# A change to a kernel

A Trainium2 kernel in raw Bass. Each change is traced through the code before it is run; then its result is given, and at the end why.

## The inputs

From the reference program:

~~~python
kernel_name = 'mk_vit_tower_cls_d1_tok_img768_r4_b87bd7'
~~~

The reference program's inputs, by name, type and shape:

~~~text
x: float32 [16, 3, 96, 96]
cls_tok: float32 [1, 1, 192]
L0_tok_W: float32 [3840, 192]
L0_tok_b: float32 [192]
L0_tok_gamma: float32 [192]
L0_tok_beta: float32 [192]
L0_attn_w_qkv: float32 [192, 576]
L0_attn_b_qkv: float32 [576]
L0_attn_w_l: float32 [12, 12]
L0_attn_b_l: float32 [12]
L0_attn_w_w: float32 [12, 12]
L0_attn_b_w: float32 [12]
L0_attn_w_proj: float32 [192, 192]
L0_attn_b_proj: float32 [192]
L0_ffn_router_w: float32 [8, 192]
L0_ffn_w1: float32 [8, 512, 192]
L0_ffn_w2: float32 [8, 192, 512]
~~~

## The kernel

This version passes the check below. Parts that the changes do not touch are left out, as marked.

~~~python
from contextlib import ExitStack
import concourse.bass as bass
from concourse import mybir
F32 = mybir.dt.float32
U32 = mybir.dt.uint32
I32 = mybir.dt.int32
ALU = mybir.AluOpType
ACT = mybir.ActivationFunctionType
AX = mybir.AxisListType
P = 128
IMAGES = 16
SIDE = 96
PATCH = 16
GRID = SIDE // PATCH
TOK = GRID * GRID + 1
T = IMAGES * TOK
TILES = -(-T // P)
TP = TILES * P
TAIL = T - (TILES - 1) * P
C = 192
HC = C // 2
HEADS = 12
DH = C // HEADS
SCALE = DH ** -0.5
EXPERTS = 8
INNER = 512
IC = INNER // P
TOPK = 2
FIRST = 0
ROUTED = range(1, EXPERTS)
SLOTS = (TOPK * T - len(ROUTED)) // P + len(ROUTED)
REGION = TILES * P
SPARE = len(ROUTED) * REGION
NEVER = 2 * SPARE
NOROW = SPARE + P
FILL = 9
EARLY = (TILES - 2) * P
REST = T - EARLY
WIN = PATCH + 2
KIN = 3 * WIN * WIN
KC = -(-(KIN + 1) // P)
SHIFTS = 5
LEAD = 2
CHUNK_ORDER = tuple(range(KC))
# ... lines 45 to 53 left out
OFFSETS = ((1, 1), (2, 2), (2, 0), (0, 2), (0, 0))
PLACES = window_places()
PLANES = tuple(max(len(p[3]) for p in PLACES[P * k:P * k + P]) for k in range(KC))
CHUNK_W = tuple(n * C + LEAD * P for n in PLANES)
CHUNK_AT = tuple(sum(CHUNK_W[:k]) for k in range(KC + 1))
PAIRS = IMAGES // 2
GM = HEADS * TOK
GQ = HEADS // 3
CHK = 3 * TOK
EPS = 1e-5
STEP = 0.1
QH = 310
CW = C + 1
NOID = 4 * TP
RING = 4
VWS = 3
PART = 2
EMB_BANKS = (0, 1, 2, 3, 3)
TILE_AFTER = {((P * (i + 1) - 1) // TOK if i < TILES - 1 else IMAGES - 1) // 2: i for i in range(TILES)}
def build(nc, patches, pixels, gamma, base, ident, w_in, mix_l, bias_l, mix_w, bias_w,
          w_out, router, consts, w1, w2, out):
    with ExitStack() as ctx:
        def sb(name, shape, dt=F32):
            return ctx.enter_context(nc.sbuf_tensor(name, shape, dt))
        def sem(name):
            return ctx.enter_context(nc.semaphore(name))
        ps = ctx.enter_context(nc.psum_tensor("ps", [P, 8, 512], F32))
# ... lines 81 to 84 left out
        def part(size):
            taken[0] += size
            assert taken[0] <= 2 * IMAGES * GM
            return early[:, taken[0] - size:taken[0]]
# ... lines 89 to 94 left out
        xrows = nc.dram_tensor("xrows", (NOROW, CW), F32, kind="Internal").ap()
        vrows = nc.dram_tensor("vrows", (T, C), F32, kind="Internal").ap()
        yrows = nc.dram_tensor("yrows", (TOPK * TP, C), F32, kind="Internal").ap()
# ... lines 98 to 112 left out
        earlier_token = cuts[0]
        steps = cuts[1].rearrange("p (e i) -> p e i", e=EXPERTS)
        upto_expert = cuts[2].rearrange("p (e f) -> p e f", e=EXPERTS)
        slot_no, first_row, spare_row, region, iot = cuts[3:8]
# ... lines 117 to 126 left out
        ones = sb("ones", [P, P])
# ... lines 128 to 151 left out
        top = sb("top", [P, TILES, 8])
        tid = sb("tid", [P, TILES, 8], U32)
        r1 = sb("r1", [P, TILES])
        r2 = sb("r2", [P, TILES])
        oh = sb("oh", [P, 2, TILES, EXPERTS])
        om = sb("om", [P, TILES, EXPERTS])
        before = sb("before", [P, TILES + 1, EXPERTS])
        ge5 = sb("ge5", [1, EXPERTS, TILES])
# ... lines 160 to 184 left out
        ld_wm = sem("ld_wm")
        ld_bl = sem("ld_bl")
        ld_rt = sem("ld_rt")
# ... lines 188 to 201 left out
        id_set = sem("id_set")
# ... lines 203 to 207 left out
        qk_ready = sem("qk_ready")
        ks_pair = sem("ks_pair")
        xs_ready = sem("xs_ready")
        vs_ps = sem("vs_ps")
        vb_ready = sem("vb_ready")
        counts_read = sem("counts_read")
        ks_act = sem("ks_act")
        s_done = sem("s_done")
        vn_ps = sem("vn_ps")
        vn_ready = sem("vn_ready")
# ... lines 218 to 228 left out
        ot_done = sem("ot_done")
# ... lines 230 to 238 left out
        cleared = sem("cleared")
        lg_ps = sem("lg_ps")
        lg_ready = sem("lg_ready")
        ex_ready = sem("ex_ready")
        pr_ready = sem("pr_ready")
        m_ready = sem("m_ready")
        rank_ps = sem("rank_ps")
        idx_ready = sem("idx_ready")
        rows_ready = sem("rows_ready")
        et_ready = sem("et_ready")
# ... lines 249 to 274 left out
            def pixels_in(i):
                sp.dma_start(later[:, i - LEAD, :, :].rearrange("p k t -> p (k t)"), pixels[i - LEAD]).then_inc(ld_p[i], 16)
# ... lines 277 to 352 left out
        def _(pool):
# ... lines 354 to 367 left out
            def second_norm(i):
                n = SPREADS.index((1, i)) + 1
                pool.wait_ge(spread_ready, n)
                root(n - 1, mv[:, i, 1:2], rs[:, i:i + 1], eps_in, rs_ready, n)
# ... lines 372 to 377 left out
            def values_here(j):
                pool.wait_ge(v_back[min(i for i in range(TILES) if WHOLE[i + 1] >= 2 * j + 2)], 96)
                if j >= VWS:
                    pool.wait_ge(pv_done, j - VWS + 1)
            def values_mixed(j, a):
                for q in range(0, GQ, PART):
                    nc.gpsimd.tensor_tensor(
                        vw[:, j % VWS, a, q:q + PART, :], v3[:, 2 * j + a, :].unsqueeze(1).to_broadcast([CHK, PART, C]),
                        wm[:, q:q + PART, :], ALU.mult).then_inc(vw_set, 1)
            def root2(i):
                pool.wait_ge(spread2_ready, i + 1)
                root(2 * TILES + i, mv[:, i, 1:2], r2s[:, i:i + 1], eps2_in, rs2_ready, i + 1)
            def second_row(i):
                pool.wait_ge(x2_ready, i + 1)
                nc.gpsimd.tensor_copy(xid[:, i, 1, 0:C], xid[:, i, 0, 0:C]).then_inc(row_made, 1)
            def scatter(i):
                n = P if i < TILES - 1 else TAIL
                pool.wait_ge(row_made, i + 1)
                pool.wait_ge(idx_ready, i + 1)
                for k in range(TOPK):
                    nc.gpsimd.indirect_dma_start(
                        out=xrows, out_offset=bass.IndirectOffsetOnAxis(ap=sidx[0:n, k, i:i + 1], axis=0),
                        in_=xid[0:n, i, k, :], in_offset=None, bounds_check=SPARE - 1, oob_is_err=False).then_inc(scattered, 16)
            pool.wait_ge(ld_wm, 48)
            values_here(0)
            values_mixed(0, 0)
# ... lines 404 to 410 left out
            second_norm(TILES - 1)
            pool.wait_ge(ld_rt, 64)
            nc.gpsimd.tensor_copy(xid[:, :, :, C:CW], ids).then_inc(id_set, 1)
            for j in range(PAIRS):
                if j + 2 < PAIRS:
                    values_here(j + 2)
                    values_mixed(j + 2, 0)
                    values_mixed(j + 2, 1)
                if j - 1 in TILE_AFTER:
                    root2(TILE_AFTER[j - 1])
                    second_row(TILE_AFTER[j - 1])
                if j - 3 in TILE_AFTER:
                    if TILE_AFTER[j - 3] == 0:
                        pool.wait_ge(cleared, 32)
                        pool.wait_ge(id_set, 1)
                    scatter(TILE_AFTER[j - 3])
            root2(TILES - 1)
            scatter(TILES - 3)
            second_row(TILES - 1)
            scatter(TILES - 2)
            scatter(TILES - 1)
            def slot_ids(t):
                pool.wait_ge(ld_g[t], 16)
                nc.gpsimd.tensor_copy(sid[:, t:t + 1], xg[:, t, C:CW]).then_inc(sid_ready, 1)
            slot_ids(0)
            for t in range(SLOTS):
                if t + 1 < SLOTS:
                    slot_ids(t + 1)
                pool.wait_ge(sid_ready, t + 1)
                pool.wait_ge(y_ready, t + 1)
                nc.gpsimd.indirect_dma_start(
                    out=yrows, out_offset=bass.IndirectOffsetOnAxis(ap=sid[:, t:t + 1], axis=0),
                    in_=yo[:, t % 4, :], in_offset=None, bounds_check=TOPK * TP - 1, oob_is_err=False).then_inc(y_out[t % 4], 16)
            for b in range(4):
                pool.wait_ge(y_out[b], 16 * len(range(b, SLOTS, 4)))
        @block.scalar
        def _(act):
# ... lines 448 to 451 left out
            def normal_t(i):
                act.wait_ge(xnt_ps, i + 1)
                nc.scalar.activation(xnt[0:HC, :, P * i:P * i + P], ps[0:HC, 5, 0:2 * P].rearrange("p (c t) -> p c t", c=2),
                                     ACT.Copy).then_inc(xnt_ready, 1)
            def values_out(i):
                act.wait_ge(vn_ps, i + 1)
                nc.scalar.activation(vn[:, i, :], ps[:, 7, 0:C], ACT.Copy).then_inc(vn_ready, 1)
            def queries_keys_out(i):
                act.wait_ge(qk_ps, i + 1)
                nc.scalar.activation(qk[0:HC, :, P * i:P * i + P], ps[0:HC, 6, :].rearrange("p (n t) -> p n t", n=4),
                                     ACT.Copy).then_inc(qk_ready, 1)
# ... lines 463 to 466 left out
            def tile_t(i):
                act.wait_ge(x2t_ps, i + 1)
                nc.scalar.activation(x2t[:, :, P * i:P * i + P], ps[0:HC, X2_BANKS[i], 0:2 * P].rearrange("p (c t) -> p c t", c=2),
                                     ACT.Copy).then_inc(x2t_ready, 1)
            def expo(j):
                act.wait_ge(sub_done, j + 1)
                nc.scalar.activation(prob[:, j % 2, :], prob[:, j % 2, :], ACT.Exp).then_inc(exp_done, 1)
            def natural(j):
                act.wait_ge(pv_done, j + 1)
                if j >= 1:
                    act.wait_ge(ot_ps, j)
                nc.scalar.activation(on[:, :], ps[:, 2, 0:C], ACT.Copy).then_inc(oh_ready, 1)
            def turned(j):
                act.wait_ge(pt_ps, j + 1)
                if j >= 2:
                    act.wait_ge(pv_done, j - 1)
                nc.scalar.activation(pt[:, j % 2, :, :], ps[0:CHK, 4 + j % 2, :].rearrange("p (c n) -> p c n", c=GQ),
                                     ACT.Copy).then_inc(pt_done, 1)
            def scale_some(lo, hi, c, a, z):
                for g in range(lo, hi):
                    scale_keys(c, g, a, z)
# ... lines 488 to 491 left out
            queries_keys_out(1)
            act.wait_ge(wl_scaled, 1)
            act.wait_ge(qk_ready, 2)
            scale_some(0, 6, 1, *PAIR_2)
            values_out(1)
# ... lines 497 to 501 left out
            queries_keys_out(2)
            act.wait_ge(qk_ready, 3)
            scale_some(0, 4, 0, *GROUP_B)
            values_out(2)
            scale_some(4, 9, 0, *GROUP_B)
            expo(2)
            natural(0)
            normal_t(3)
            scale_some(9, HEADS, 0, *GROUP_B)
            for j in range(1, PAIRS):
                turned(j)
                if j <= 2:
                    values_out(j + 2)
                if j - 2 in TILE_AFTER:
                    tile_t(TILE_AFTER[j - 2])
                if j == 3:
                    scale_some(6, HEADS, 1, *GROUP_C)
                if j + 2 < PAIRS:
                    expo(j + 2)
                if j <= 2:
                    queries_keys_out(j + 2)
                if j == 2:
                    act.wait_ge(qk_ready, TILES)
                    scale_some(0, 6, 1, *GROUP_C)
                natural(j)
                if j == 1:
                    normal_t(4)
            tile_t(TILES - 2)
            tile_t(TILES - 1)
            act.wait_ge(lg_ready, 1)
            nc.scalar.activation(pr[:, :, :], lg[:, :, :], ACT.Exp).then_inc(ex_ready, 1)
            def hidden(i):
                act.wait_ge(w1_done, i + 1)
                nc.scalar.activation(gt[:, i, 0:EARLY], ps[:, UP_BANKS[i], 0:EARLY], ACT.Silu).then_inc(g_done, 1)
            def hidden_rest(b):
                act.wait_ge(w1t_done, 2 * b + 2)
                nc.scalar.activation(gt[:, 2 * b:2 * b + 2, EARLY:T], ps[:, REST_BANKS[b], 0:2 * REST].rearrange("p (i t) -> p i t", i=2),
                                     ACT.Silu).then_inc(g_done, 1)
# ... lines 540 to 560 left out
        def _(dve):
            count = [0]
            def link(ins):
                count[0] += 1
                ins.then_inc(dchain, 1)
                dve.wait_ge(dchain, count[0])
# ... lines 567 to 578 left out
            def first(i):
                dve.wait_ge(tok_done, i + 1)
                link(nc.vector.bn_stats(st[:, i, :], ps[:, EMB_BANKS[i], 0:C]))
                nc.vector.bn_aggr(mu[:, i, :], st[:, i, :]).then_inc(spread_ready, 1)
                dve.wait_ge(spread_ready, SPREADS.index((0, i)) + 1)
                nc.vector.scalar_tensor_tensor(out=h[:, i, :], in0=ps[:, EMB_BANKS[i], 0:C], scalar=mu[:, i, 0:1], in1=gam[:, :],
                                               op0=ALU.subtract, op1=ALU.mult).then_inc(emb_read, 1)
            def second(i):
                dve.wait_ge(emb_read, i + 1)
                dve.wait_ge(rs_ready, SPREADS.index((0, i)) + 1)
                link(nc.vector.scalar_tensor_tensor(out=h[:, i, :], in0=h[:, i, :], scalar=re[:, i:i + 1], in1=bas[:, i, :],
                                                    op0=ALU.mult, op1=ALU.add))
                link(nc.vector.bn_stats(st[:, i, :], h[:, i, :]))
                nc.vector.bn_aggr(mv[:, i, :], st[:, i, :]).then_inc(spread_ready, 1)
            def third(i):
                dve.wait_ge(rs_ready, SPREADS.index((1, i)) + 1)
                nc.vector.tensor_scalar(xn[:, i, :], h[:, i, :], mv[:, i, 0:1], rs[:, i:i + 1],
                                        ALU.subtract, ALU.mult).then_inc(xn_ready, 1)
            def keys(j, c):
                dve.wait_ge(qk_ready, (74 * j + 73) // P + 1)
                nc.vector.tensor_tensor(
                    ks[0:HC, c, 2 * j:2 * j + 2, :].rearrange("p a (g m) -> p a g m", g=HEADS),
                    qk[0:HC, 2 + c, 2 * j * TOK:2 * (j + 1) * TOK].rearrange("p (a m) -> p a m", a=2).unsqueeze(2).to_broadcast([HC, 2, HEADS, TOK]),
                    wls[:, c, :].unsqueeze(1).unsqueeze(3).to_broadcast([HC, 2, HEADS, TOK]), ALU.mult).then_inc(ks_pair, 1)
            def value_sums(n):
                a, z = VSUM[n]
                dve.wait_ge(xnt_ready, (z * TOK - 1) // P + 1)
                for c in range(2):
                    rows = HC + 1 - c
                    nc.vector.reduce_sum(xsum[0:rows, c, a:z], xnt[0:rows, c, a * TOK:z * TOK].rearrange("p (b m) -> p b m", m=TOK), AX.X).then_inc(xs_ready, 1)
            def value_bias(n):
                a, z = VSUM[n]
                dve.wait_ge(vs_ps, n + 1)
                for c in range(2):
                    nc.vector.tensor_scalar(vb[:, c, a:z], ps[0:HC, 3, VS_AT + c * IMAGES + a:VS_AT + c * IMAGES + z], bw[:, c:c + 1], None, ALU.mult).then_inc(vb_ready, 1)
# ... lines 614 to 631 left out
            def soft_a(j):
                b = j % 2
                dve.wait_ge(s_done, j + 1)
                sc = ps[:, b, 0:GM].rearrange("p (g m) -> p g m", g=HEADS)
                link(nc.vector.reduce_max(mx[:, b, :], sc, AX.X))
                if j >= 2:
                    dve.wait_ge(pt_ps, j - 1)
                nc.vector.tensor_tensor(prob[:, b, :].rearrange("p (g m) -> p g m", g=HEADS), sc,
                                        mx[:, b, :].unsqueeze(2).to_broadcast([P, HEADS, TOK]), ALU.subtract).then_inc(sub_done, 1)
            def soft_b(j):
                b = j % 2
                dve.wait_ge(exp_done, j + 1)
                pb = prob[:, b, :].rearrange("p (g m) -> p g m", g=HEADS)
                link(nc.vector.reduce_sum(sm[:, b, :], pb, AX.X))
                shares = ps[:, b, GM:GM + HEADS]
                link(nc.vector.reciprocal(shares, sm[:, b, :]))
                nc.vector.tensor_tensor(pb, pb, shares.unsqueeze(2).to_broadcast([P, HEADS, TOK]), ALU.mult).then_inc(p_done, 1)
            def heads_out(j):
                dve.wait_ge(ot_ps, j + 1)
                dve.wait_ge(vb_ready, 2 if 2 * j + 2 <= VSUM[0][1] else 4)
                nc.vector.tensor_tensor(
                    ot[0:HC, :, 2 * j * TOK:2 * (j + 1) * TOK].rearrange("p c (a t) -> p c a t", a=2),
                    ps[0:HC, 6, 0:2 * P].rearrange("p (c a t) -> p c a t", c=2, a=2)[:, :, :, 0:TOK],
                    vb[:, :, 2 * j:2 * j + 2].unsqueeze(3).to_broadcast([HC, 2, 2, TOK]), ALU.add).then_inc(ot_done, 1)
            def norm2a(i):
                dve.wait_ge(pj_done, i + 1)
                nc.vector.tensor_tensor(h[:, i, :], h[:, i, :], ps[:, 3, 0:C], ALU.add).then_inc(h1_ready, 1)
                dve.wait_ge(h1_ready, i + 1)
                link(nc.vector.bn_stats(st[:, i, :], h[:, i, :]))
                nc.vector.bn_aggr(mv[:, i, :], st[:, i, :]).then_inc(spread2_ready, 1)
            def norm2b(i):
                dve.wait_ge(rs2_ready, i + 1)
                nc.vector.tensor_scalar(xid[:, i, 0, 0:C], h[:, i, :], mv[:, i, 0:1], r2s[:, i:i + 1],
                                        ALU.subtract, ALU.mult).then_inc(x2_ready, 1)
            def choose(i):
                dve.wait_ge(lg_ps, i + 1)
                scores = ps[:, 7, LOGITS + EXPERTS * i:LOGITS + EXPERTS * (i + 1)]
                link(nc.vector.max(top[:, i, :], scores))
                link(nc.vector.max_index(tid[:, i, :], top[:, i, :], scores))
                link(nc.vector.tensor_tensor(oh[:, :, i, :], iot.unsqueeze(1).to_broadcast([P, TOPK, EXPERTS]),
                                             tid[:, i, 0:TOPK].unsqueeze(2).to_broadcast([P, TOPK, EXPERTS]), ALU.is_equal))
                nc.vector.tensor_tensor(om[:, i, :], oh[:, 0, i, :], oh[:, 1, i, :], ALU.add).then_inc(m_ready, 1)
                if i < TILES - 1:
                    dve.wait_ge(m_ready, i + 1)
                    link(nc.vector.tensor_tensor(before[:, i + 1, :], before[:, i, :] if i else region, om[:, i, :], ALU.add))
            def place(i):
                dve.wait_ge(rank_ps, i + 1)
                link(nc.vector.tensor_tensor(
                    s4[:, :, i, :], oh[:, :, i, :],
                    ps[:, RANK_BANKS[i], 0:EXPERTS].unsqueeze(1).to_broadcast([P, TOPK, EXPERTS]), ALU.mult))
                link(nc.vector.reduce_sum(sl[:, :, i], s4[:, :, i, :], AX.X))
                nc.vector.tensor_copy(sidx[:, :, i], sl[:, :, i]).then_inc(idx_ready, 1)
            soft_a(0)
            keys(1, 1)
# ... lines 686 to 689 left out
            second(3)
            soft_b(1)
            third(3)
            first(4)
            dve.wait_ge(pads_set, 4)
            value_sums(0)
            keys(3, 1)
            soft_a(2)
            second(4)
            soft_b(2)
            third(4)
            dve.wait_ge(ld_wm, 48)
            for j in range(1, PAIRS):
                if j == 1:
                    value_bias(0)
                heads_out(j - 1)
                if j == 4:
                    value_bias(1)
                if j == 2:
                    keys(5, 0)
                if j + 2 < PAIRS:
                    soft_a(j + 2)
                if j == 3:
                    value_sums(1)
                if j - 1 in TILE_AFTER:
                    norm2a(TILE_AFTER[j - 1])
                if j - 3 in TILE_AFTER:
                    place(TILE_AFTER[j - 3])
                if j + 2 < PAIRS:
                    soft_b(j + 2)
                if j == 1:
                    keys(4, 1)
                if j == 2:
                    keys(5, 1)
                if j in (3, 4):
                    keys(j + 3, 0)
                if j - 1 in TILE_AFTER and j < PAIRS - 1:
                    norm2b(TILE_AFTER[j - 1])
                if j - 2 in TILE_AFTER and j < PAIRS - 1:
                    choose(TILE_AFTER[j - 2])
            heads_out(PAIRS - 1)
            choose(TILES - 3)
            norm2a(TILES - 1)
            norm2b(TILES - 2)
            place(TILES - 3)
            norm2b(TILES - 1)
            choose(TILES - 2)
            place(TILES - 2)
            choose(TILES - 1)
            place(TILES - 1)
            nc.vector.tensor_tensor(ge5[:, :, :], ps[0:1, RANK_BANKS[-1], COUNTS:COUNTS + EXPERTS].unsqueeze(2).to_broadcast([1, EXPERTS, TILES]),
                                    steps[0:1, :, :], ALU.is_gt).then_inc(counts_read, 1)
            nc.vector.tensor_tensor(lg[:, :, :], ps[:, 7, LOGITS:LOGITS + TILES * EXPERTS].rearrange("p (i e) -> p i e", e=EXPERTS),
                                    top[:, :, 0:1].to_broadcast([P, TILES, EXPERTS]), ALU.subtract).then_inc(lg_ready, 1)
            dve.wait_ge(counts_read, 1)
            link(nc.vector.reduce_sum(tl[:, :], ge5[:, :, :], AX.X))
            link(nc.vector.tensor_tensor(b8[:, :, :], tl[:, :].unsqueeze(1).to_broadcast([1, EXPERTS, EXPERTS]), upto_expert[0:1, :, :], ALU.mult))
# ... lines 747 to 806 left out
        def _(pe):
# ... lines 808 to 815 left out
            def embed(i, some=CHUNK_ORDER):
                pe.wait_ge(ld_p[i], 16)
                if i == 4:
                    pe.wait_ge(emb_read, 4)
                for k in some:
                    m = nc.tensor.matmul(ps[:, EMB_BANKS[i], 0:C], later[:, i - LEAD, k, :], wsum[:, k, :],
                                         start=(k == CHUNK_ORDER[0]), stop=(k == CHUNK_ORDER[-1]))
                if some[-1] == CHUNK_ORDER[-1]:
                    m.then_inc(tok_done, 1)
            def turn_normal(i):
                pe.wait_ge(xn_ready, i + 1)
                if i >= 1:
                    pe.wait_ge(xnt_ready, i)
                if i == 4:
                    pe.wait_ge(pt_done, 2)
                for c in range(2):
                    m = nc.tensor.transpose(ps[0:HC, 5, P * c:P * c + P], xn[:, i, HC * c:HC * c + HC], idn[:, :])
                m.then_inc(xnt_ps, 1)
            def values(i):
                pe.wait_ge(xnt_ready, i + 1)
                if i >= 1:
                    pe.wait_ge(vn_ready, i)
                for c in range(2):
                    kk = HC + 1 - c
                    m = nc.tensor.matmul(ps[:, 7, 0:C], xnt[0:kk, c, P * i:P * i + P], wqkv[0:kk, c, 2 * C:3 * C],
                                         start=(c == 0), stop=(c == 1))
                m.then_inc(vn_ps, 1)
            def queries_keys(i):
                pe.wait_ge(xnt_ready, i + 1)
                if i >= 1:
                    pe.wait_ge(qk_ready, i)
                if i >= 3:
                    pe.wait_ge(ot_done, i - 2)
                for n in range(4):
                    for c in range(2):
                        kk = HC + 1 - c
                        m = nc.tensor.matmul(ps[0:HC, 6, P * n:P * n + P], wqkv[0:kk, c, HC * n:HC * n + HC],
                                             xnt[0:kk, c, P * i:P * i + P], start=(c == 0), stop=(c == 1))
                m.then_inc(qk_ps, 1)
            def scores(j):
                if j >= 2:
                    pe.wait_ge(p_done, j - 1)
                for c in range(2):
                    kk = HC + 1 - c
                    if (j, c) in KEYS_ACT:
                        pe.wait_ge(ks_act, KEYS_ACT[j, c])
                    else:
                        pe.wait_ge(ks_pair, KEYS_DVE.index((j, c)) + 1)
                    for a in range(2):
                        img = 2 * j + a
                        m = nc.tensor.matmul(ps[64 * a:64 * a + 64, j % 2, 0:GM], qk[0:kk, c, img * TOK:img * TOK + 64],
                                             ks[0:kk, c, img, :], start=(c == 0), stop=(c == 1))
                m.then_inc(s_done, 1)
            def turn(j):
                pe.wait_ge(p_done, j + 1)
                if j >= 2:
                    pe.wait_ge(pt_done, j - 1)
                if j in (1, 3):
                    pe.wait_ge(xnt_ready, TILES - 1 if j == 1 else TILES)
                for c in range(GQ):
                    m = nc.tensor.transpose(ps[0:CHK, 4 + j % 2, P * c:P * c + P], prob[:, j % 2, CHK * c:CHK * c + CHK], idn[:, :])
                m.then_inc(pt_ps, 1)
            def weigh(j):
                b = j % 2
                pe.wait_ge(pt_done, j + 1)
                pe.wait_ge(vw_set, 2 * (GQ // PART) * (j + 1))
                if j >= 1:
                    pe.wait_ge(oh_ready, j)
                for q in range(GQ):
                    for a in range(2):
                        m = nc.tensor.matmul(ps[64 * a:64 * a + 64, 2, 0:C], pt[:, b, q, 64 * a:64 * a + 64],
                                             vw[:, j % VWS, a, q, :], start=(q == 0), stop=(q == GQ - 1))
                m.then_inc(pv_done, 1)
            def turn_out(j):
                pe.wait_ge(oh_ready, j + 1)
                if j >= 1:
                    pe.wait_ge(ot_done, j)
                if j <= 2:
                    pe.wait_ge(qk_ready, j + 3)
                if j - 3 in TILE_AFTER:
                    pe.wait_ge(idx_ready, TILE_AFTER[j - 3] + 1)
                for c in range(2):
                    m = nc.tensor.transpose(ps[0:HC, 6, P * c:P * c + P], on[:, HC * c:HC * c + HC], idn[:, :])
                m.then_inc(ot_ps, 1)
            def value_totals(n):
                a, z = VSUM[n]
                pe.wait_ge(xs_ready, 2 * n + 2)
                if n == 0:
                    pe.wait_ge(emb_read, TILES)
                else:
                    pe.wait_ge(h1_ready, 1)
                for o in range(2):
                    for c in range(2):
                        kk = HC + 1 - c
                        m = nc.tensor.matmul(ps[0:HC, 3, VS_AT + o * IMAGES + a:VS_AT + o * IMAGES + z], wqkv[0:kk, c, 2 * C + HC * o:2 * C + HC * o + HC],
                                             xsum[0:kk, c, a:z], start=(c == 0), stop=(c == 1))
                m.then_inc(vs_ps, 1)
            def project(i):
                pe.wait_ge(ot_done, {v: k for k, v in TILE_AFTER.items()}[i] + 1)
                pe.wait_ge(vb_ready, 2 if i == 0 else 4)
                if i >= 1:
                    pe.wait_ge(h1_ready, i)
                for c in range(2):
                    kk = HC + 1 - c
                    m = nc.tensor.matmul(ps[:, 3, 0:C], ot[0:kk, c, P * i:P * i + P], wo[0:kk, c, :], start=(c == 0), stop=(c == 1))
                m.then_inc(pj_done, 1)
            def turn2(i):
                pe.wait_ge(x2_ready, i + 1)
                if i == 0:
                    pe.wait_ge(vn_ready, TILES)
                elif i < TILES - 1:
                    pe.wait_ge(m_ready, i)
                else:
                    pe.wait_ge(oh_ready, PAIRS)
                for c in range(2):
                    m = nc.tensor.transpose(ps[0:HC, X2_BANKS[i], P * c:P * c + P], xid[:, i, 0, HC * c:HC * c + HC], idn[:, :])
                m.then_inc(x2t_ps, 1)
            def logits(i):
                pe.wait_ge(x2t_ready, i + 1)
                if i >= 1:
                    pe.wait_ge(m_ready, i)
                for c in range(2):
                    m = nc.tensor.matmul(ps[:, 7, LOGITS + EXPERTS * i:LOGITS + EXPERTS * (i + 1)], x2t[:, c, P * i:P * i + P], rw[:, c, :],
                                         start=(c == 0), stop=(c == 1))
                m.then_inc(lg_ps, 1)
            def rank(i):
                pe.wait_ge(m_ready, i + 1)
                b = RANK_BANKS[i]
                so_far = before[:, i, :] if i else region
                if i < TILES - 2:
                    pe.wait_ge(ot_done, OUT_AT_RANK[i])
                elif i == TILES - 2:
                    pe.wait_ge(idx_ready, i)
                else:
                    pe.wait_ge(h1_ready, TILES)
                    nc.tensor.matmul(ps[:, b, COUNTS:COUNTS + EXPERTS], ones[:, :], so_far, start=True, stop=False)
                    nc.tensor.matmul(ps[:, b, COUNTS:COUNTS + EXPERTS], ones[:, :], om[:, i, :], start=False, stop=True)
                nc.tensor.matmul(ps[:, b, 0:EXPERTS], ones[:, :], so_far, start=True, stop=False)
                nc.tensor.matmul(ps[:, b, 0:EXPERTS], earlier_token, om[:, i, :], start=False, stop=True).then_inc(rank_ps, 1)
            embed(2)
            pe.wait_ge(ld_idn, 16)
            turn_normal(0)
# ... lines 958 to 975 left out
            embed(4, CHUNK_ORDER[4:])
            turn_normal(3)
            weigh(0)
            value_totals(0)
            pe.wait_ge(ld_rt, 64)
            for j in range(1, PAIRS):
                turn(j)
                if j - 2 in TILE_AFTER:
                    turn2(TILE_AFTER[j - 2])
                turn_out(j - 1)
                if j + 2 < PAIRS:
                    scores(j + 2)
                if j <= 2:
                    values(j + 2)
                    queries_keys(j + 2)
                if j == 1:
                    turn_normal(4)
                if j - 2 in TILE_AFTER and j < PAIRS - 1:
                    logits(TILE_AFTER[j - 2])
                if j - 3 in TILE_AFTER:
                    rank(TILE_AFTER[j - 3])
                if j - 1 in TILE_AFTER and j < PAIRS - 1:
                    project(TILE_AFTER[j - 1])
                weigh(j)
                if j == 3:
                    value_totals(1)
            def up(i, c):
                m = nc.tensor.matmul(ps[:, UP_BANKS[i], 0:EARLY], w1d[:, c, P * i:P * i + P], x2t[:, c, 0:EARLY], start=(c == 0), stop=(c == 1))
                if c == 1:
                    m.then_inc(w1_done, 1)
            def up_rest(i):
                if i == 2:
                    pe.wait_ge(idx_ready, TILES - 1)
                elif i == 0:
                    pe.wait_ge(x2t_ready, TILES)
                for c in range(2):
                    o = REST * (i % 2)
                    m = nc.tensor.matmul(ps[:, REST_BANKS[i // 2], o:o + REST], w1d[:, c, P * i:P * i + P], x2t[:, c, EARLY:T],
                                         start=(c == 0), stop=(c == 1))
                m.then_inc(w1t_done, 1)
            def down(i):
                rows = P if i < TILES - 1 else TAIL
                b, o = DOWN[i]
                if i == 0:
                    pe.wait_ge(counts_read, 1)
                pe.wait_ge(g_done, IC if i < 2 else IC + 2)
                for q in range(IC):
                    m = nc.tensor.matmul(ps[0:rows, b, o:o + C], gt[:, q, P * i:P * i + rows], w2d[:, q, :],
                                         start=(q == 0), stop=(q == IC - 1))
                m.then_inc(w2_done, 1)
            project(TILES - 2)
            logits(TILES - 3)
            turn_out(PAIRS - 1)
            pe.wait_ge(ld_d, 32)
            up(0, 0)
            project(TILES - 1)
            up(0, 1)
            rank(TILES - 3)
            turn2(TILES - 2)
            up(1, 0)
            logits(TILES - 2)
            turn2(TILES - 1)
            up(1, 1)
            rank(TILES - 2)
            logits(TILES - 1)
            up(2, 0)
            up(2, 1)
            rank(TILES - 1)
            up(3, 0)
            up(3, 1)
            for i in range(IC):
# ... lines 1047 to 1092 left out
                down(i)
CONSTS = [P, EXPERTS * TILES, EXPERTS * EXPERTS, SLOTS, SLOTS, SLOTS, EXPERTS, EXPERTS, TILES * TOPK]
CONSTS = tuple(sum(CONSTS[:i + 1]) for i in range(len(CONSTS)))
RANK_BANKS = (6, 6, 6, 6, 3)
LOGITS = 2 * P
DOWN = ((3, 0), (3, C), (2, 0), (0, 0), (7, LOGITS + TILES * EXPERTS))
VSUM = ((0, 10), (10, IMAGES))
VS_AT = 2 * C
COUNTS = 2 * C
SPREADS = [(0, 0), (0, 1), (1, 0), (1, 1), (0, 2), (1, 2), (0, 3), (1, 3), (0, 4), (1, 4)]
WHOLE = [0] + [P * (i + 1) // TOK for i in range(TILES - 1)] + [IMAGES]
PAIR_2, GROUP_B, GROUP_C = (4, 6), (6, 10), (12, IMAGES)
KEYS_DVE = ((0, 0), (0, 1), (1, 0), (1, 1), (2, 0), (3, 1), (4, 1), (5, 0), (5, 1), (6, 0), (7, 0))
KEYS_ACT = {(2, 1): HEADS, (3, 0): 2 * HEADS, (4, 0): 2 * HEADS, (6, 1): 3 * HEADS, (7, 1): 3 * HEADS}
UP_BANKS, REST_BANKS = (0, 1, 4, 5), (2, 6)
X2_BANKS = (7, 7, 7, 7, 2)
OUT_AT_RANK = [min(j + 3, PAIRS) for j in sorted(TILE_AFTER)]
HOLE_DOWN = 2
def kernel(x, cls_tok, L0_tok_W, L0_tok_b, L0_tok_gamma, L0_tok_beta, L0_attn_w_qkv, L0_attn_b_qkv, L0_attn_w_l, L0_attn_b_l,
# ... lines 1112 to 1150 left out
    region = np.zeros((P, EXPERTS), np.float32)
    region[0] = start
# ... lines 1153 to 1159 left out
    arrays = {
# ... lines 1161 to 1164 left out
        "bias_l": np.tile(np.repeat(f(L0_attn_b_l), TOK), IMAGES)[None],
# ... lines 1166 to 1175 left out
    for name, a in arrays.items():
        sent[f"in_{name}"] = np.ascontiguousarray(a)
        args.append(nc.dram_tensor(f"in_{name}", a.shape, F32, kind="ExternalInput").ap())
    args.append(nc.dram_tensor("out", (T, C), F32, kind="ExternalOutput").ap())
# ... lines 1180 to 1183 left out
~~~

## The check

Each version is built for the chip and then run in the instruction-level simulator with its race detector on. The run must end, and the outputs must be finite and agree with the reference within bounds. A version can fail by a data race, a semaphore race, a deadlock, NaN or inf, wrong values, a read of memory that it has not written, or a refusal by the build. The simulator fills memory that was never written with NaN and refuses most reads of bytes that still belong to an earlier tile.

## Change 1, to the kernel above

~~~diff
--- before.py
+++ after.py
@@ -211,6 +211,7 @@
         vs_ps = sem("vs_ps")
         vb_ready = sem("vb_ready")
         counts_read = sem("counts_read")
+        counts_ps = sem("counts_ps")
         ks_act = sem("ks_act")
         s_done = sem("s_done")
         vn_ps = sem("vn_ps")
@@ -242,6 +243,9 @@
         ex_ready = sem("ex_ready")
         pr_ready = sem("pr_ready")
         m_ready = sem("m_ready")
+        tid_ready = sem("tid_ready")
+        oh_set = sem("oh_set")
+        before_set = sem("before_set")
         rank_ps = sem("rank_ps")
         idx_ready = sem("idx_ready")
         rows_ready = sem("rows_ready")
@@ -411,24 +415,48 @@
             second_norm(TILES - 1)
             pool.wait_ge(ld_rt, 64)
             nc.gpsimd.tensor_copy(xid[:, :, :, C:CW], ids).then_inc(id_set, 1)
-            for j in range(PAIRS):
-                if j + 2 < PAIRS:
-                    values_here(j + 2)
-                    values_mixed(j + 2, 0)
-                    values_mixed(j + 2, 1)
-                if j - 1 in TILE_AFTER:
-                    root2(TILE_AFTER[j - 1])
-                    second_row(TILE_AFTER[j - 1])
-                if j - 3 in TILE_AFTER:
-                    if TILE_AFTER[j - 3] == 0:
-                        pool.wait_ge(cleared, 32)
-                        pool.wait_ge(id_set, 1)
-                    scatter(TILE_AFTER[j - 3])
-            root2(TILES - 1)
-            scatter(TILES - 3)
-            second_row(TILES - 1)
-            scatter(TILES - 2)
-            scatter(TILES - 1)
+            def share_out(i):
+                pool.wait_ge(oh_set, i + 1)
+                nc.gpsimd.tensor_tensor(om[:, i, :], oh[:, 0, i, :], oh[:, 1, i, :], ALU.add).then_inc(m_ready, 1)
+                pool.wait_ge(m_ready, i + 1)
+                nc.gpsimd.tensor_tensor(before[:, i + 1, :], before[:, i, :] if i else region, om[:, i, :], ALU.add).then_inc(before_set, 1)
+            values_here(2)
+            values_mixed(2, 0)
+            values_mixed(2, 1)
+            values_here(3)
+            values_mixed(3, 0)
+            values_mixed(3, 1)
+            values_here(4)
+            values_mixed(4, 0)
+            values_mixed(4, 1)
+            root2(0)
+            second_row(0)
+            values_here(5)
+            values_mixed(5, 0)
+            values_mixed(5, 1)
+            values_here(6)
+            values_mixed(6, 0)
+            share_out(0)
+            values_mixed(6, 1)
+            root2(1)
+            second_row(1)
+            pool.wait_ge(cleared, 32)
+            pool.wait_ge(id_set, 1)
+            scatter(0)
+            values_here(7)
+            values_mixed(7, 0)
+            values_mixed(7, 1)
+            share_out(1)
+            root2(2)
+            second_row(2)
+            scatter(1)
+            root2(3)
+            second_row(3)
+            root2(4)
+            scatter(2)
+            second_row(4)
+            scatter(3)
+            scatter(4)
             def slot_ids(t):
                 pool.wait_ge(ld_g[t], 16)
                 nc.gpsimd.tensor_copy(sid[:, t:t + 1], xg[:, t, C:CW]).then_inc(sid_ready, 1)
@@ -505,29 +533,40 @@
             values_out(2)
             scale_some(4, 9, 0, *GROUP_B)
             expo(2)
+            normal_t(3)
             natural(0)
-            normal_t(3)
             scale_some(9, HEADS, 0, *GROUP_B)
             for j in range(1, PAIRS):
-                turned(j)
-                if j <= 2:
-                    values_out(j + 2)
-                if j - 2 in TILE_AFTER:
-                    tile_t(TILE_AFTER[j - 2])
+                if j < PAIRS - 1:
+                    turned(j)
+                if j == PAIRS - 2:
+                    turned(PAIRS - 1)
+                if j == 2:
+                    normal_t(4)
                 if j == 3:
-                    scale_some(6, HEADS, 1, *GROUP_C)
+                    act.wait_ge(qk_ready, TILES)
+                    scale_some(0, 8, 1, *GROUP_C)
+                    tile_t(0)
+                if j == 4:
+                    scale_some(0, 8, 0, *PAIR_7)
+                if j == 5:
+                    tile_t(1)
                 if j + 2 < PAIRS:
                     expo(j + 2)
-                if j <= 2:
-                    queries_keys_out(j + 2)
+                if j == 1:
+                    values_out(3)
+                    queries_keys_out(3)
+                natural(j)
                 if j == 2:
-                    act.wait_ge(qk_ready, TILES)
-                    scale_some(0, 6, 1, *GROUP_C)
-                natural(j)
-                if j == 1:
-                    normal_t(4)
-            tile_t(TILES - 2)
-            tile_t(TILES - 1)
+                    values_out(4)
+                    queries_keys_out(4)
+                if j == 3:
+                    scale_some(8, HEADS, 1, *GROUP_C)
+                if j == 4:
+                    scale_some(8, HEADS, 0, *PAIR_7)
+            tile_t(2)
+            tile_t(3)
+            tile_t(4)
             act.wait_ge(lg_ready, 1)
             nc.scalar.activation(pr[:, :, :], lg[:, :, :], ACT.Exp).then_inc(ex_ready, 1)
             def hidden(i):
@@ -663,22 +702,27 @@
                 dve.wait_ge(rs2_ready, i + 1)
                 nc.vector.tensor_scalar(xid[:, i, 0, 0:C], h[:, i, :], mv[:, i, 0:1], r2s[:, i:i + 1],
                                         ALU.subtract, ALU.mult).then_inc(x2_ready, 1)
-            def choose(i):
+            def choose_a(i):
                 dve.wait_ge(lg_ps, i + 1)
                 scores = ps[:, 7, LOGITS + EXPERTS * i:LOGITS + EXPERTS * (i + 1)]
                 link(nc.vector.max(top[:, i, :], scores))
-                link(nc.vector.max_index(tid[:, i, :], top[:, i, :], scores))
-                link(nc.vector.tensor_tensor(oh[:, :, i, :], iot.unsqueeze(1).to_broadcast([P, TOPK, EXPERTS]),
-                                             tid[:, i, 0:TOPK].unsqueeze(2).to_broadcast([P, TOPK, EXPERTS]), ALU.is_equal))
+                nc.vector.max_index(tid[:, i, :], top[:, i, :], scores).then_inc(tid_ready, 1)
+                dve.wait_ge(tid_ready, i + 1)
+                nc.vector.tensor_tensor(oh[:, :, i, :], iot.unsqueeze(1).to_broadcast([P, TOPK, EXPERTS]),
+                                        tid[:, i, 0:TOPK].unsqueeze(2).to_broadcast([P, TOPK, EXPERTS]), ALU.is_equal).then_inc(oh_set, 1)
+            def choose_b(i):
+                dve.wait_ge(oh_set, i + 1)
                 nc.vector.tensor_tensor(om[:, i, :], oh[:, 0, i, :], oh[:, 1, i, :], ALU.add).then_inc(m_ready, 1)
                 if i < TILES - 1:
                     dve.wait_ge(m_ready, i + 1)
-                    link(nc.vector.tensor_tensor(before[:, i + 1, :], before[:, i, :] if i else region, om[:, i, :], ALU.add))
+                    dve.wait_ge(before_set, i)
+                    nc.vector.tensor_tensor(before[:, i + 1, :], before[:, i, :] if i else region, om[:, i, :], ALU.add).then_inc(before_set, 1)
             def place(i):
                 dve.wait_ge(rank_ps, i + 1)
+                dve.wait_ge(m_ready, i + 1)
                 link(nc.vector.tensor_tensor(
                     s4[:, :, i, :], oh[:, :, i, :],
-                    ps[:, RANK_BANKS[i], 0:EXPERTS].unsqueeze(1).to_broadcast([P, TOPK, EXPERTS]), ALU.mult))
+                    ps[:, RANK_BANKS[i], RANK_AT[i]:RANK_AT[i] + EXPERTS].unsqueeze(1).to_broadcast([P, TOPK, EXPERTS]), ALU.mult))
                 link(nc.vector.reduce_sum(sl[:, :, i], s4[:, :, i, :], AX.X))
                 nc.vector.tensor_copy(sidx[:, :, i], sl[:, :, i]).then_inc(idx_ready, 1)
             soft_a(0)
@@ -690,54 +734,65 @@
             second(3)
             soft_b(1)
             third(3)
-            first(4)
+            soft_a(2)
+            keys(3, 1)
+            soft_b(2)
             dve.wait_ge(pads_set, 4)
             value_sums(0)
-            keys(3, 1)
-            soft_a(2)
+            first(4)
+            dve.wait_ge(ld_wm, 48)
+            soft_a(3)
+            value_bias(0)
+            heads_out(0)
+            soft_b(3)
             second(4)
-            soft_b(2)
+            keys(4, 1)
             third(4)
-            dve.wait_ge(ld_wm, 48)
-            for j in range(1, PAIRS):
-                if j == 1:
-                    value_bias(0)
-                heads_out(j - 1)
-                if j == 4:
-                    value_bias(1)
-                if j == 2:
-                    keys(5, 0)
-                if j + 2 < PAIRS:
-                    soft_a(j + 2)
-                if j == 3:
-                    value_sums(1)
-                if j - 1 in TILE_AFTER:
-                    norm2a(TILE_AFTER[j - 1])
-                if j - 3 in TILE_AFTER:
-                    place(TILE_AFTER[j - 3])
-                if j + 2 < PAIRS:
-                    soft_b(j + 2)
-                if j == 1:
-                    keys(4, 1)
-                if j == 2:
-                    keys(5, 1)
-                if j in (3, 4):
-                    keys(j + 3, 0)
-                if j - 1 in TILE_AFTER and j < PAIRS - 1:
-                    norm2b(TILE_AFTER[j - 1])
-                if j - 2 in TILE_AFTER and j < PAIRS - 1:
-                    choose(TILE_AFTER[j - 2])
-            heads_out(PAIRS - 1)
-            choose(TILES - 3)
-            norm2a(TILES - 1)
-            norm2b(TILES - 2)
-            place(TILES - 3)
-            norm2b(TILES - 1)
-            choose(TILES - 2)
-            place(TILES - 2)
-            choose(TILES - 1)
+            heads_out(1)
+            keys(5, 0)
+            soft_a(4)
+            norm2a(0)
+            soft_b(4)
+            norm2b(0)
+            keys(5, 1)
+            heads_out(2)
+            soft_a(5)
+            keys(6, 0)
+            soft_b(5)
+            value_sums(1)
+            choose_a(0)
+            heads_out(3)
+            value_bias(1)
+            soft_a(6)
+            norm2a(1)
+            soft_b(6)
+            norm2b(1)
+            place(0)
+            heads_out(4)
+            soft_a(7)
+            soft_b(7)
+            choose_a(1)
+            heads_out(5)
+            norm2a(2)
+            heads_out(6)
+            place(1)
+            norm2b(2)
+            norm2a(3)
+            choose_a(2)
+            heads_out(7)
+            choose_b(2)
+            norm2b(3)
+            norm2a(4)
+            place(2)
+            choose_a(3)
+            choose_b(3)
+            norm2b(4)
+            place(3)
+            choose_a(4)
+            choose_b(4)
             place(TILES - 1)
-            nc.vector.tensor_tensor(ge5[:, :, :], ps[0:1, RANK_BANKS[-1], COUNTS:COUNTS + EXPERTS].unsqueeze(2).to_broadcast([1, EXPERTS, TILES]),
+            dve.wait_ge(counts_ps, 1)
+            nc.vector.tensor_tensor(ge5[:, :, :], ps[0:1, 6, 0:EXPERTS].unsqueeze(2).to_broadcast([1, EXPERTS, TILES]),
                                     steps[0:1, :, :], ALU.is_gt).then_inc(counts_read, 1)
             nc.vector.tensor_tensor(lg[:, :, :], ps[:, 7, LOGITS:LOGITS + TILES * EXPERTS].rearrange("p (i e) -> p i e", e=EXPERTS),
                                     top[:, :, 0:1].to_broadcast([P, TILES, EXPERTS]), ALU.subtract).then_inc(lg_ready, 1)
@@ -892,8 +947,6 @@
                     pe.wait_ge(ot_done, j)
                 if j <= 2:
                     pe.wait_ge(qk_ready, j + 3)
-                if j - 3 in TILE_AFTER:
-                    pe.wait_ge(idx_ready, TILE_AFTER[j - 3] + 1)
                 for c in range(2):
                     m = nc.tensor.transpose(ps[0:HC, 6, P * c:P * c + P], on[:, HC * c:HC * c + HC], idn[:, :])
                 m.then_inc(ot_ps, 1)
@@ -923,8 +976,10 @@
                 pe.wait_ge(x2_ready, i + 1)
                 if i == 0:
                     pe.wait_ge(vn_ready, TILES)
-                elif i < TILES - 1:
-                    pe.wait_ge(m_ready, i)
+                elif i <= 2:
+                    pe.wait_ge(idx_ready, i)
+                elif i == 3:
+                    pe.wait_ge(tid_ready, 3)
                 else:
                     pe.wait_ge(oh_ready, PAIRS)
                 for c in range(2):
@@ -933,25 +988,30 @@
             def logits(i):
                 pe.wait_ge(x2t_ready, i + 1)
                 if i >= 1:
-                    pe.wait_ge(m_ready, i)
+                    pe.wait_ge(tid_ready, i)
                 for c in range(2):
                     m = nc.tensor.matmul(ps[:, 7, LOGITS + EXPERTS * i:LOGITS + EXPERTS * (i + 1)], x2t[:, c, P * i:P * i + P], rw[:, c, :],
                                          start=(c == 0), stop=(c == 1))
                 m.then_inc(lg_ps, 1)
             def rank(i):
                 pe.wait_ge(m_ready, i + 1)
-                b = RANK_BANKS[i]
+                if i >= 1:
+                    pe.wait_ge(before_set, i)
+                b, o = RANK_BANKS[i], RANK_AT[i]
                 so_far = before[:, i, :] if i else region
-                if i < TILES - 2:
-                    pe.wait_ge(ot_done, OUT_AT_RANK[i])
-                elif i == TILES - 2:
-                    pe.wait_ge(idx_ready, i)
-                else:
+                n = P if i < TILES - 1 else TAIL
+                if i == 2:
+                    pe.wait_ge(ot_done, PAIRS)
+                elif i == 3:
+                    pe.wait_ge(idx_ready, 3)
+                elif i == 4:
                     pe.wait_ge(h1_ready, TILES)
-                    nc.tensor.matmul(ps[:, b, COUNTS:COUNTS + EXPERTS], ones[:, :], so_far, start=True, stop=False)
-                    nc.tensor.matmul(ps[:, b, COUNTS:COUNTS + EXPERTS], ones[:, :], om[:, i, :], start=False, stop=True)
-                nc.tensor.matmul(ps[:, b, 0:EXPERTS], ones[:, :], so_far, start=True, stop=False)
-                nc.tensor.matmul(ps[:, b, 0:EXPERTS], earlier_token, om[:, i, :], start=False, stop=True).then_inc(rank_ps, 1)
+                nc.tensor.matmul(ps[:, b, o:o + EXPERTS], ones[:, :], so_far, start=True, stop=False)
+                nc.tensor.matmul(ps[:, b, o:o + EXPERTS], earlier_token[0:n, :], om[0:n, i, :], start=False, stop=True).then_inc(rank_ps, 1)
+            def counts():
+                pe.wait_ge(idx_ready, 4)
+                nc.tensor.matmul(ps[:, 6, 0:EXPERTS], ones[:, :], before[:, 4, :], start=True, stop=False)
+                nc.tensor.matmul(ps[:, 6, 0:EXPERTS], ones[0:TAIL, :], om[0:TAIL, 4, :], start=False, stop=True).then_inc(counts_ps, 1)
             embed(2)
             pe.wait_ge(ld_idn, 16)
             turn_normal(0)
@@ -976,29 +1036,50 @@
             embed(4, CHUNK_ORDER[4:])
             turn_normal(3)
             weigh(0)
+            pe.wait_ge(ld_rt, 64)
+            turn(1)
+            turn_out(0)
+            scores(3)
             value_totals(0)
-            pe.wait_ge(ld_rt, 64)
-            for j in range(1, PAIRS):
-                turn(j)
-                if j - 2 in TILE_AFTER:
-                    turn2(TILE_AFTER[j - 2])
-                turn_out(j - 1)
-                if j + 2 < PAIRS:
-                    scores(j + 2)
-                if j <= 2:
-                    values(j + 2)
-                    queries_keys(j + 2)
-                if j == 1:
-                    turn_normal(4)
-                if j - 2 in TILE_AFTER and j < PAIRS - 1:
-                    logits(TILE_AFTER[j - 2])
-                if j - 3 in TILE_AFTER:
-                    rank(TILE_AFTER[j - 3])
-                if j - 1 in TILE_AFTER and j < PAIRS - 1:
-                    project(TILE_AFTER[j - 1])
-                weigh(j)
-                if j == 3:
-                    value_totals(1)
+            values(3)
+            queries_keys(3)
+            weigh(1)
+            turn(2)
+            turn_out(1)
+            scores(4)
+            turn_normal(4)
+            project(0)
+            weigh(2)
+            values(4)
+            queries_keys(4)
+            turn(3)
+            turn_out(2)
+            scores(5)
+            turn2(0)
+            weigh(3)
+            logits(0)
+            turn(4)
+            turn_out(3)
+            value_totals(1)
+            scores(6)
+            project(1)
+            weigh(4)
+            rank(0)
+            turn(5)
+            turn_out(4)
+            scores(7)
+            turn2(1)
+            weigh(5)
+            logits(1)
+            turn(6)
+            turn_out(5)
+            turn(7)
+            weigh(6)
+            project(2)
+            turn_out(6)
+            rank(1)
+            project(3)
+            weigh(7)
             def up(i, c):
                 m = nc.tensor.matmul(ps[:, UP_BANKS[i], 0:EARLY], w1d[:, c, P * i:P * i + P], x2t[:, c, 0:EARLY], start=(c == 0), stop=(c == 1))
                 if c == 1:
@@ -1023,24 +1104,25 @@
                     m = nc.tensor.matmul(ps[0:rows, b, o:o + C], gt[:, q, P * i:P * i + rows], w2d[:, q, :],
                                          start=(q == 0), stop=(q == IC - 1))
                 m.then_inc(w2_done, 1)
-            project(TILES - 2)
-            logits(TILES - 3)
-            turn_out(PAIRS - 1)
+            turn2(2)
             pe.wait_ge(ld_d, 32)
+            turn_out(7)
+            logits(2)
             up(0, 0)
-            project(TILES - 1)
+            project(4)
+            turn2(3)
             up(0, 1)
-            rank(TILES - 3)
-            turn2(TILES - 2)
+            rank(2)
+            logits(3)
             up(1, 0)
-            logits(TILES - 2)
-            turn2(TILES - 1)
+            turn2(4)
             up(1, 1)
-            rank(TILES - 2)
-            logits(TILES - 1)
+            rank(3)
+            logits(4)
             up(2, 0)
             up(2, 1)
-            rank(TILES - 1)
+            rank(4)
+            counts()
             up(3, 0)
             up(3, 1)
             for i in range(IC):
@@ -1093,17 +1175,17 @@
                 down(i)
 CONSTS = [P, EXPERTS * TILES, EXPERTS * EXPERTS, SLOTS, SLOTS, SLOTS, EXPERTS, EXPERTS, TILES * TOPK]
 CONSTS = tuple(sum(CONSTS[:i + 1]) for i in range(len(CONSTS)))
-RANK_BANKS = (6, 6, 6, 6, 3)
+RANK_BANKS = (7, 7, 6, 6, 3)
 LOGITS = 2 * P
 DOWN = ((3, 0), (3, C), (2, 0), (0, 0), (7, LOGITS + TILES * EXPERTS))
 VSUM = ((0, 10), (10, IMAGES))
 VS_AT = 2 * C
-COUNTS = 2 * C
+RANK_AT = (LOGITS + TILES * EXPERTS, LOGITS + TILES * EXPERTS, 0, 0, 0)
 SPREADS = [(0, 0), (0, 1), (1, 0), (1, 1), (0, 2), (1, 2), (0, 3), (1, 3), (0, 4), (1, 4)]
 WHOLE = [0] + [P * (i + 1) // TOK for i in range(TILES - 1)] + [IMAGES]
-PAIR_2, GROUP_B, GROUP_C = (4, 6), (6, 10), (12, IMAGES)
-KEYS_DVE = ((0, 0), (0, 1), (1, 0), (1, 1), (2, 0), (3, 1), (4, 1), (5, 0), (5, 1), (6, 0), (7, 0))
-KEYS_ACT = {(2, 1): HEADS, (3, 0): 2 * HEADS, (4, 0): 2 * HEADS, (6, 1): 3 * HEADS, (7, 1): 3 * HEADS}
+PAIR_2, GROUP_B, GROUP_C, PAIR_7 = (4, 6), (6, 10), (12, IMAGES), (14, IMAGES)
+KEYS_DVE = ((0, 0), (0, 1), (1, 0), (1, 1), (2, 0), (3, 1), (4, 1), (5, 0), (5, 1), (6, 0))
+KEYS_ACT = {(2, 1): HEADS, (3, 0): 2 * HEADS, (4, 0): 2 * HEADS, (6, 1): 3 * HEADS, (7, 1): 3 * HEADS, (7, 0): 4 * HEADS}
 UP_BANKS, REST_BANKS = (0, 1, 4, 5), (2, 6)
 X2_BANKS = (7, 7, 7, 7, 2)
 OUT_AT_RANK = [min(j + 3, PAIRS) for j in sorted(TILE_AFTER)]
~~~

### Trace

**Step 1. The hunks, in order.**
- Semaphores `counts_ps`, `tid_ready`, `oh_set`, `before_set` are added.
- Pool: the pair loop is unrolled. `share_out(0)` and `share_out(1)` now make `om` and `before` for tiles 0 and 1.
- Scalar: `normal_t(3)`, `normal_t(4)`, `turned(7)`, `values_out` and `queries_keys_out` move. PAIR_7 scaling is added.
- Vector: `choose` splits into `choose_a` and `choose_b`. `place` reads at `RANK_AT[i]`. The order is rewritten, and `ge5` reads bank 6, columns 0:8, after `counts_ps`.
- PE: `turn_out` loses its `idx_ready` wait; `turn2`, `logits` and `rank` get new waits; `counts()` writes bank 6, columns 0:8. The order is unrolled.
- Constants: ranks 0 and 1 go to bank 7 at column 296, ranks 2 and 3 to bank 6, rank 4 to bank 3. `KEYS_DVE` loses (7,0), and `KEYS_ACT` gains it at 48.

**Step 2. Constants.** T = 592, TILES = 5, TAIL = 80, EARLY = 384, REST = 208, PAIRS = 8, and TILE_AFTER = {1:0, 3:1, 5:2, 6:3, 7:4}. WHOLE is [0, 3, 6, 10, 13, 16].

**Step 3. Do two engines increment `m_ready` and `before_set` without order?** Pool makes `m_ready` 1 and 2, Vector 3 to 5. Before `choose_b(2)`, Vector executes `place(1)` with `dve.wait_ge(m_ready, i + 1)`, which is 2. For `before_set`, `choose_b(2)` waits for 2 before its increment to 3. Those lines order the two producers.

**Step 4. Does `share_out(1)` read `before[:, 1]` before it is written?** `share_out(0)` wrote it on Pool, and no Pool wait names `before_set`. The wait `pool.wait_ge(m_ready, 2)` is met by a later Pool instruction on the same partitions. The Trainium skill says each Q7 core is strict FIFO and that core k serves the same 16 partitions of every instruction, so no other core's bytes are read. Completion of the later `om` add on all cores follows each core's share of the earlier add. The hazard looks covered, though less directly than by its own wait.

**Step 5. Key counts.** Vector issues keys (3,1), (4,1), (5,0), (5,1), (6,0), as in `KEYS_DVE`. Scalar finishes GROUP_C (`ks_act` 36) after `natural(3)` and PAIR_7 (48) after `natural(4)`. `scores(6)` needs 36 and `scores(7)` 48. Both stand on PE after the `weigh` that the corresponding `natural` waits for, so there is no cycle. The body of `scale_keys` is left out.

**Step 6. Deadlock, first trips.** Vector's `soft_a(3)`, `value_bias(0)`, `heads_out(0)` need `scores(3)`, `value_totals(0)`, `turn_out(0)`. `value_totals(0)` waits for `emb_read` 5, from `first(4)`, which stands ahead of `soft_a(3)`. `turn(1)` waits for `xnt_ready` 4, and `normal_t(3)` now precedes `natural(0)`. `turn_normal(4)` needs `third(4)`, ahead of `heads_out(1)` on Vector. No cycle appears.

**Step 7. Deadlock, middle and last.** Pool stops in `share_out(0)` until `oh_set` 1, which needs `logits(0)`. PE issues that after `weigh(3)`, whose `vw_set` 16 came from pair 3, earlier on Pool. `weigh(6)` needs 28, after `share_out(0)`. `scatter(0)` waits for `place(0)`, hence `rank(0)`, issued after `weigh(4)` (20, already made). `turn(7)` before `weigh(6)` needs `p_done` 8: `scores(7)` is earlier and `soft_b(7)` follows `heads_out(4)`. `turned(7)` needs `pv_done` 6, from `weigh(5)`. `rank(1)` needs `share_out(1)`, after values of pair 7 (`pv_done` 5). These all advance.

**Step 8. Bank 7.** `rank(0)` follows `m_ready` 1, which follows `oh_set` 1 and so `tid_ready` 1; both score reads are done. `turn2(1)` waits for `idx_ready` 1, so `place(0)` has read. `turn2(2)` waits for `idx_ready` 2. `turn2(3)` waits for `tid_ready` 3, after `choose_a(2)`. Logits occupy 256:296, transposes 0:256, ranks 296:304. Clearing the written bits leaves the logits' data. The later `down(4)` at 296:488 is held by `g_done`, which follows Scalar's `lg_ready` wait. Bank 7 is ordered.

**Step 9. Bank 6 without the removed wait in `turn_out`.** Ranks 0 and 1 no longer live there, so that wait has nothing left to guard. `rank(2)` waits for `ot_done` 8, `rank(3)` for `idx_ready` 3, `counts()` for `idx_ready` 4. All writes up to `counts()` are ordered after the prior reads.

**Step 10. Who writes bank 6 after `counts()`, and is it held until `ge5` has read?** `counts()` writes `ps[:, 6, 0:EXPERTS]` and raises `counts_ps`. Vector waits for that and reads `ps[0:1, 6, 0:EXPERTS]` into `ge5`, raising `counts_read`. On PE, `up(3, 0)`, `up(3, 1)` and the rest passes follow. `REST_BANKS = (2, 6)`, so `up_rest(2)` writes `ps[:, 6, 0:208]`, the very columns of the counts. Its wait is `if i == 2: pe.wait_ge(idx_ready, TILES - 1)`, which is 4. That value was already needed by `counts()` and comes from `place(3)`, well before `ge5`. `up_rest(3)` writes 208:416 of the same bank with no wait.

**Step 11. Can another wait close it?** Formerly the counts lay in bank 3 at column 384, and `pe.wait_ge(counts_read, 1)` in `down(0)` guarded bank 3. That is the only printed PE wait on `counts_read`, and `down` consumes `gt` made from the `up` passes. `up_rest(0)` waits for `x2t_ready` 5, Scalar's copy, which says nothing of `ge5`. The `up` matmuls use banks 0, 1, 4, 5 and carry no wait. Lines 1047 to 1092, which hold the calls, are left out; the printed `up_rest` itself has no guard, and the old layout needed none.

**Step 12. Is the overlap realistic?** After `counts()`, Vector may still have `place(4)`'s linked operations before `ge5`. PE has a few independent matmuls before `up_rest(2)`. Whatever the timing, no printed chain orders the read before the write. The Trainium skill also makes a PE write beside a Vector read in one bank and quadrant a collision. If PE won, the expert counts themselves would be overwritten.

**Step 13. Remaining places.** `before[:, 4, :]` is written by `choose_b(3)`, and `rank(4)` waits for `before_set` 4. The `[0:TAIL]` operands are legal with contraction 80. The pad rows drop out of the counts, which matches the rows that are scattered. `ge5` uses only partition 0, written by `counts()`.

**Step 14. Weighing.** The waits on the unrolled queues are consistent, and no deadlock shows. The one fault found is the move of the counts into bank 6 while `up_rest(2)` kept its old wait for `idx_ready` 4. The write and the `ge5` read of `ps[0:1, 6, 0:8]` are unordered, so the race detector is expected to report a data race. The remaining doubt is the left-out loop body.

Verdict before the run: it fails with a data race (chance of passing: 17 in 100).

### Result

The version failed with a data race.

~~~text
PsumBankConflict: PSUM bank conflict (core 0): DVE READ(ps) and the earlier PE WRITE(ps) both use PSUM bank 6, partitions 0-31, and nothing orders them: the earlier instruction is PE instruction #309 and engine DVE is only synchronized with PE instructions through #300.
Prior Instruction I-2255 :  PE Matmult out=[dt.float32@ps_set+3280:[[4096, 128], [1, 208]]] in=[dt.float32@x2t_set+384:[[1280, 96], [1, 208]], dt.float32@w1d_set+384:[[1024, 96], [1, 128]]] start_tensor_calc=True stop_tensor_calc=False tile_size=(128, 128) tile_position=(0, 0) 
Current Instruction I-1633 : DVE TensorTensor wait:S[counts_ps]>=1 out=[dt.float32@ge5_set:[[40, 1], [1, 40]]] in=[dt.float32@ps_set+3072:[[4096, 1], [1, 8], [0, 5]], dt.float32@con_set+128:[[306, 1], [1, 40]]] op=AluOpType.is_gt  update:S[counts_read]++1
~~~

## Trying a fix

Step 10 found it. Offset 3280 is bank 6, column 208, so PE #309 is the first matmul of `up_rest(3)`; 3072 is the `ge5` read. A repair can hold both rest passes until `counts_read` is 1. The wait in `up_rest(2)` covers both.

~~~diff
--- before.py
+++ after.py
@@ -1087,5 +1087,5 @@
             def up_rest(i):
                 if i == 2:
-                    pe.wait_ge(idx_ready, TILES - 1)
+                    pe.wait_ge(counts_read, 1)
                 elif i == 0:
                     pe.wait_ge(x2t_ready, TILES)
~~~

Queue order holds `up_rest(3)` behind the new wait, so both bank 6 writes follow the read. `ge5` stands after `place(3)`, so the replaced count is still implied. The read needs only `rank(4)` and `counts()`, both issued earlier on PE, so no cycle is visible. The remaining risk is a fault after `ge5` that the stop hid, in the left-out tail or in the values from the trimmed pad rows. Chance of passing: 87 in 100.

The patched version passed the check.

The run confirms that the new wait in `up_rest(2)` clears the conflict and hides no second fault from the check; the patched version was not run on a chip. It cures the fault and gives up the overlap of the last two rest passes with Vector's work up to `ge5`. That `up_rest(3)` stands behind `up_rest(2)` on PE rests on the left-out calls in lines 1047 to 1092; the passing run bears it out. The forecast's "needs only `rank(4)` and `counts()`" is too narrow: `choose_a(4)` ahead of it needs `logits(4)`, also earlier on PE.

## Why change 1 failed

The deciding rule is in the message and in the Trainium skill's PSUM page: accesses of two engines to one bank and quadrant must be ordered, even at disjoint columns. Before the change the counts lay in bank 3 at column 384, and `pe.wait_ge(counts_read, 1)` in `down(0)` guarded them. A chip could be harmed, depending on timing: for accesses that overlap, the page reports a collision error and wrong reads.

The trace in hindsight. Steps 10 and 11 decided it, and both hold. The message stopped at `up_rest(3)`, whose columns 208:416 miss the counts; `up_rest(2)`, which step 10 put first, overlaps their bytes and was equally unordered. The doubt about the left-out calls is settled: the writes do follow `counts()` with no wait that helps. Step 5 leaned on the unseen `scale_keys`. Since the patched version passes, the simulator found no fault in steps 3 to 9; it settles nothing for a chip on step 4's Pool read of `before`.

To carry over. When a result is moved to another PSUM bank, list every other engine's uses of the same bank and quadrant, and every later write over the result's bytes. Check that each is ordered against the accesses that it can meet, even where the columns differ. Its own wait, a wait ahead of it in its queue, or a chain of waits will do. A wait that guarded the old bank does not move along.
